# A change to a kernel

A Trainium2 kernel in raw Bass. Each change is traced through the code before it is run; then its result is given, and at the end why.

## The inputs

From the reference program:

~~~python
kernel_name = 'mk_decoder_preln_d2_seqx_r8_780c8b'
~~~

The reference program's inputs, by name, type and shape:

~~~text
x: float32 [64, 64, 128]
ctx_1024: float32 [64, 64, 128]
mask_Bx1x1xS2_ff0: float32 [64, 1, 1, 64]
L0_attn_W_qkv: float32 [128, 384]
L0_attn_b_qkv: float32 [384]
L0_attn_W_out: float32 [128, 128]
L0_attn_b_out: float32 [128]
L0_attn_w_sur: float32 [128]
L0_attn_b_sur: float32 []
L0_attn_threshold: float32 []
L0_xattn_tgt_bias: float32 [1, 1, 64, 64]
L0_xattn_src_wq: float32 [128, 128]
L0_xattn_src_bq: float32 [128]
L0_xattn_src_wk: float32 [128, 128]
L0_xattn_src_bk: float32 [128]
L0_xattn_src_wv: float32 [128, 128]
L0_xattn_src_bv: float32 [128]
L0_xattn_src_wo: float32 [128, 128]
L0_xattn_src_bo: float32 [128]
L0_xattn_tgt_wq: float32 [128, 128]
L0_xattn_tgt_bq: float32 [128]
L0_xattn_tgt_wk: float32 [128, 128]
L0_xattn_tgt_bk: float32 [128]
L0_xattn_tgt_wv: float32 [128, 128]
L0_xattn_tgt_bv: float32 [128]
L0_xattn_tgt_wo: float32 [128, 128]
L0_xattn_tgt_bo: float32 [128]
L0_xattn_lstm_w: float32 [384, 512]
L0_xattn_lstm_b: float32 [512]
L0_xattn_ffn_w1: float32 [128, 512]
L0_xattn_ffn_b1: float32 [512]
L0_xattn_ffn_w2: float32 [512, 128]
L0_xattn_ffn_b2: float32 [128]
L0_ffn_w_red: float32 [128, 16]
L0_ffn_wg: float32 [8, 16]
L0_ffn_W1: float32 [8, 128, 256]
L0_ffn_b1: float32 [8, 256]
L0_ffn_W2: float32 [8, 256, 128]
L0_ffn_b2: float32 [8, 128]
L1_attn_wq: float32 [128, 1024]
L1_attn_wk: float32 [128, 1024]
L1_attn_wv: float32 [128, 1024]
L1_attn_wo: float32 [1024, 128]
L1_attn_W1: float32 [16, 64, 64]
L1_attn_b1: float32 [16, 1, 64]
L1_attn_theta: float32 [16, 64, 1]
L1_attn_theta_bias: float32 [16, 1, 1]
L1_attn_alpha: float32 [64]
L1_attn_gamma: float32 [16, 1, 64]
L1_attn_beta: float32 [16, 1, 64]
L1_xattn_w1: float32 [128, 512]
L1_xattn_b1: float32 [512]
L1_xattn_w2: float32 [512, 128]
L1_xattn_b2: float32 [128]
L1_xattn_g1: float32 [128]
L1_xattn_beta1: float32 [128]
L1_xattn_g2: float32 [128]
L1_xattn_beta2: float32 [128]
L1_xattn_g3: float32 [128]
L1_xattn_beta3: float32 [128]
L1_ffn_gate_W: float32 [128, 8]
L1_ffn_W1: float32 [8, 128, 256]
L1_ffn_b1: float32 [8, 256]
L1_ffn_W2: float32 [8, 256, 128]
L1_ffn_b2: float32 [8, 128]
~~~

## The kernel

This version passes the check below. Parts that the changes do not touch are left out, as marked.

~~~python
import itertools
from contextlib import ExitStack
import numpy as np
import concourse.bass as bass
from concourse import mybir
F32 = mybir.dt.float32
BF16 = mybir.dt.bfloat16
ACT = mybir.ActivationFunctionType
ALU = mybir.AluOpType
AX_X = mybir.AxisListType.X
P = 128
C = 128
SEQ = 64
BATCH = 64
TOKENS = SEQ * BATCH
TILES = TOKENS // P
GT = 4
GB = 2 * GT
GN = GT * P
GROUPS = TILES // GT
# ... lines 21 to 33 left out
E = 8
EH = 256
EC = EH // P
# ... lines 37 to 41 left out
EXPERT_TILES = TILES + E - 1
# ... lines 43 to 46 left out
class Signals:
# ... lines 48 to 55 left out
    def runs(self):
        nums = sorted(s.num for s in self.made.values())
        starts = [n for n in nums if n - 1 not in nums]
        ends = [n + 1 for n in nums if n + 1 not in nums]
        return [range(a, b) for a, b in zip(starts, ends)]
# ... lines 61 to 70 left out
class Shared:
    def __init__(self, four_banks, nc, I, out, sb, tiles, pair, bank, x_all, seq_x, seq_c, arena, ident, eps5, eps6, one, x_cur,
                 ctx_cur, x_norm, lstm_wx, lstm_wh, lstm_b, ln_vector, ln_scalar, transpose_tiles):
        self.nc, self.I, self.out, self.sb, self.tiles, self.pair, self.bank = nc, I, out, sb, tiles, pair, bank
        self.x_all, self.seq_x, self.seq_c, self.arena, self.ident = x_all, seq_x, seq_c, arena, ident
        self.eps5, self.eps6, self.one, self.x_cur, self.ctx_cur, self.x_norm = eps5, eps6, one, x_cur, ctx_cur, x_norm
# ... lines 77 to 79 left out
def bcast(ap, axis, count):
    a = ap.unsqueeze(axis)
    shape = list(a.shape)
    shape[axis] = count
    return a.broadcast_to(shape)
# ... lines 85 to 90 left out
def _build(nc, I, out, whole):
    def sb(name, shape, stack=whole, dtype=F32):
        return stack.enter_context(nc.sbuf_tensor(name, shape, dtype))
# ... lines 94 to 97 left out
    def bank(i):
        return pair[i // 2][:, (i % 2) * 512:(i % 2) * 512 + 512]
    x_all = sb("x_all", [P, TILES, C])
    seq_x = sb("seq_x", [P, TOKENS])
    ident = sb("ident", [P, P])
    eps5 = sb("eps5", [P, 1])
    eps6 = sb("eps6", [P, 1])
    x_cur = sb("x_cur", [P, GT, C])
# ... lines 106 to 114 left out
    arena = sb("arena", [P, 3 * TOKENS])
    def ln_vector(e, S, tag, src, dst, affine=None):
# ... lines 117 to 123 left out
        for t in range(GT):
            nc.vector.tensor_scalar(dst[:, t, :], src[:, t, :], ln_moments[:, t, 0:1], ln_rstd[:, t:t + 1],
                                    ALU.subtract, ALU.mult).then_inc(S["ln_unit"], 1)
        if affine is not None:
            gain, shift = affine
            e.wait_ge(S["ln_unit"], GT * (n + 1))
            nc.vector.tensor_tensor(dst, dst, bcast(gain, 1, GT), ALU.mult).then_inc(S[f"{tag}_gained"], 1)
            e.wait_ge(S[f"{tag}_gained"], 1)
            nc.vector.tensor_tensor(dst, dst, bcast(shift, 1, GT), ALU.add).then_inc(S[f"{tag}_done"], 1)
# ... lines 133 to 139 left out
    def transpose_tiles(e, S, ready, ready_count, src, dst_bank, done):
        for t in range(GT):
            e.wait_ge(S[ready], ready_count(t))
            nc.tensor.transpose(dst_bank[:, t * P:(t + 1) * P], src[:, t, :], ident[:, :]).then_inc(S[done], 1)
    seq_c = arena[:, 0:TOKENS]
    lstm_wx = arena[:, TOKENS:TOKENS + 2 * GATES * C].rearrange("p (k n) -> p k n", k=2)
    m = Shared(lower, nc, I, out, sb, tiles, pair, bank, x_all, seq_x, seq_c, arena, ident, eps5, eps6, one, x_cur, ctx_cur,
# ... lines 147 to 152 stand in the diff
        phase_a(m, mem_a)
    with ExitStack() as mem_c:
        m.stack_c = mem_c
        w = phase_b(m, mem_c)
        m.c_xT = sb("c_xT", [P, GN], mem_c)
        m.h_cur = sb("h_cur", [P, GN], mem_c)
# ... lines 159 to 168 left out
def phase_a(m, stack):
    four_banks = m.four_banks
    nc, I, tiles, pair, bank, ident = m.nc, m.I, m.tiles, m.pair, m.bank, m.ident
    x_all, x_cur, ctx_cur, x_norm = m.x_all, m.x_cur, m.ctx_cur, m.x_norm
# ... lines 173 to 175 left out
    def sb(name, shape):
        return m.sb(name, shape, stack)
    w_qk = sb("w_qk", [P, 2 * C + 1])
    b_qk = sb("b_qk", [P, 2 * C + 1])
    w_v = {k: sb(f"w_v_{k}", [P, C]) for k in ("lor", "src", "tgt")}
    b_v = {k: sb(f"b_v_{k}", [P, C]) for k in ("lor", "src", "tgt")}
    w_o = {k: sb(f"w_o_{k}", [P, C]) for k in ("lor", "src", "tgt")}
# ... lines 183 to 195 left out
    x_once = sb("x_once", [P, GN])
# ... lines 197 to 202 left out
    heads = {k: (sb(f"qT_{k}", [P, GN]), sb(f"kT_{k}", [P, GB, HG, SEQ])) for k in ("lor", "src", "tgt")}
    V = {k: sb(f"V_{k}", [P, GB, PAIRS, PW]) for k in ("lor", "src", "tgt")}
    ring = {"lor": 3, "mha": 3}
# ... lines 206 to 213 left out
    room = [TOKENS + 2 * GATES * C]
# ... lines 215 to 222 left out
    oT = {k: in_arena(GN) for k in ("lor", "src", "tgt")}
# ... lines 224 to 226 left out
    with ExitStack() as sems:
        S = Signals(nc, sems)
        loads = [
# ... lines 230 to 243 left out
        for n, k in enumerate(("src", "tgt")):
            loads += [(w_v[k][:, :], I[f"L0_xattn_{k}_wv"]), (b_v[k][:, :], row(I[f"L0_xattn_{k}_bv"])),
                      (w_o[k][:, :], I[f"L0_xattn_{k}_wo"]),
                      (b_o_col[:, n:n + 1], I[f"L0_xattn_{k}_bo"].unsqueeze(1))]
            for s in "qk":
                loads += [(w_head[k + s][:, :], I[f"L0_xattn_{k}_w{s}"]),
                          (b_head[k + s][:, :], I[f"L0_xattn_{k}_b{s}"].unsqueeze(1))]
        for half in range(2):
            rows = slice(half * SEQ, half * SEQ + SEQ)
            loads += [(tgt_bias[rows, :], I["L0_xattn_tgt_bias"])]
        with nc.Block() as block:
            @block.sync
            def _(sp):
                for dst, src in loads:
                    sp.dma_start(dst, src).then_inc(S["inputs_loaded"], 16)
                sp.wait_ge(S["inputs_loaded"], 16 * len(loads))
            @block.vector
# ... lines 261 to 266 stand in the diff
                dve.wait_ge(S["V_cleared"], len(V))
                for k in V:
                    for half in range(2):
                        rows = slice(half * SEQ, half * SEQ + SEQ)
                        col = 2 * D + half
                        nc.vector.memset(V[k][rows, :, :, col:col + 1], 1.0)
                dve.wait_ge(S["head_rows"], 3)
# ... lines 274 to 276 left out
                dve.wait_ge(S["inputs_loaded"], 16 * len(loads))
# ... lines 278 to 283 left out
            def _(pool):
                nc.gpsimd.memset(ident[:, :], 0.0).then_inc(S["ident_cleared"], 1)
# ... lines 286 to 295 left out
                nc.gpsimd.affine_select(out=ident[:, :], in_=ident[:, :], compare_op=ALU.not_equal, fill=1.0,
# ... lines 297 to 310 left out
    class Units:
        def __init__(self, pre, lor, mha):
            self.pre, self.lor, self.mha = pre, lor, mha
            present = lambda order: [name for name in order if (lor if name[0] == "L" else mha)]
# ... lines 315 to 319 left out
    def place(name):
        stream = "lor" if name[0] == "L" else "mha"
# ... lines 322 to 339 left out
    def turn_tensor(e, S, U, name, half):
# ... lines 341 to 347 left out
        for p in range(4 * half, 4 * half + 4):
            tr = nc.tensor.transpose(pair[2][:, p * P:(p + 1) * P], score[stream][:, u % ring[stream], 2 * p:2 * p + 2, :],
                                     ident[:, :])
# ... lines 351 to 469 left out
        nc.gpsimd.tensor_tensor(ax, ax, score["lor"][:, u % ring["lor"], :, :], ALU.add).then_inc(S["lor_arg"], 1)
# ... lines 471 to 478 left out
    def moments_vector(e, S, tag, src):
        stats, moments, logvar, rstd = ln[tag]
        for t in range(GT):
            nc.vector.bn_stats(stats[:, t, :], src[:, t, :]).then_inc(S[f"{tag}_stats"], 1)
        for t in range(GT):
            e.wait_ge(S[f"{tag}_stats"], t + 1)
            nc.vector.bn_aggr(moments[:, t, :], stats[:, t, :]).then_inc(S[f"{tag}_moments"], 1)
    def rstd_scalar(e, S, tag):
        stats, moments, logvar, rstd = ln[tag]
        e.wait_ge(S[f"{tag}_moments"], GT)
        nc.scalar.activation(logvar[:, :], moments[:, :, 1], ACT.Ln, bias=eps5[:, 0:1]).then_inc(S[f"{tag}_logvar"], 1)
        e.wait_ge(S[f"{tag}_logvar"], 1)
        nc.scalar.activation(rstd[:, :], logvar[:, :], ACT.Exp, scale=-0.5).then_inc(S[f"{tag}_rstd"], 1)
    def unit_vector(e, S, tag, src, dst):
        stats, moments, logvar, rstd = ln[tag]
# ... lines 494 to 676 left out
        values_half_tensor(LOR_V_BANK[half], x_twice, "lor", half).then_inc(S[f"lor_v{half}"], 1)
# ... lines 678 to 684 left out
    def copy_cur_gpsimd(pool, S, U, group):
        if U.lor:
            nc.gpsimd.tensor_copy(x_cur[:, :, :], x_all[:, bass.ds(group * GT, GT), :]).then_inc(S["x_cur"], 1)
# ... lines 688 to 736 left out
            tr = nc.tensor.transpose(bank(0)[:, t * P:(t + 1) * P], o_tm["lor"][:, t, :], ident[:, :])
# ... lines 738 to 748 left out
            mm = nc.tensor.matmul(bank(1)[:, t * P:(t + 1) * P], oT["lor"][:, t * P:(t + 1) * P],
                                  w_o["lor"][:, :], start=True, stop=True)
        mm.then_inc(S["lor_y"], 1)
    def lor_add_vector(dve, S, U):
        if not U.lor:
            return
        dve.wait_ge(S["x_cur"], 1)
        dve.wait_ge(S["lor_y"], 1)
        x_flat = x_cur[:, :, :].rearrange("q t c -> q (t c)")
        nc.vector.tensor_tensor(x_flat, x_flat, bank(1), ALU.add).then_inc(S["lor_added"], 1)
        dve.wait_ge(S["lor_added"], 1)
        nc.vector.tensor_tensor(x_cur[:, :, :], x_cur[:, :, :], bcast(b_o_lor[:, :], 1, GT), ALU.add)\
            .then_inc(S["lor_added"], 1)
    def cur_moments_vector(dve, S, U):
        if U.lor:
            dve.wait_ge(S["lor_added"], 2)
            moments_vector(dve, S, "ln2", x_cur)
# ... lines 766 to 768 left out
    def cur_unit_vector(dve, S, U):
        if U.lor:
            unit_vector(dve, S, "ln2", x_cur, x_norm)
    def store_gpsimd(pool, S, U, group):
        if U.lor:
            pool.wait_ge(S["lor_added"], 2)
            nc.gpsimd.tensor_copy(x_all[:, bass.ds(group * GT, GT), :], x_cur[:, :, :])
    def normed2_tensor(pe, S, U):
        if not U.lor:
            return
        for t in range(GT):
            pe.wait_ge(S["ln2_unit"], t + 1)
            tr = nc.tensor.transpose(bank(2)[:, t * P:(t + 1) * P], x_norm[:, t, :], ident[:, :])
# ... lines 782 to 801 left out
    def tgt_q_tensor(pe, S, U):
# ... lines 803 to 805 left out
        if U.pre:
# ... lines 807 to 821 left out
    def tgt_values_tensor(pe, S, U, half):
# ... lines 823 to 825 left out
        if half == 1 and U.pre:
            pe.wait_ge(S["lor_V1"], 1)
        values_half_tensor(2 + half, xT, "tgt", half).then_inc(S[f"tgt_v{half}"], 1)
    def tgt_values_vector(dve, S, U, half):
# ... lines 830 to 832 left out
        if U.mha:
# ... lines 834 to 836 left out
    def mha_turn_tensor(pe, S, U, kind):
        if not U.mha:
# ... lines 839 to 842 left out
        for t in range(GT):
            tr = nc.tensor.transpose(bank(CONTEXT_BANK[kind])[:, t * P:(t + 1) * P], o_tm[kind][:, t, :], ident[:, :])
        tr.then_inc(S[f"{kind}_o_turned"], 1)
    def mha_turned_scalar(act, S, U, kind):
        if not U.mha:
# ... lines 848 to 850 left out
    def context_sum_tensor(pe, S, U):
        if not U.mha:
# ... lines 853 to 858 left out
    def context_sum_scalar(act, S, U, group):
        if not U.mha:
# ... lines 861 to 864 left out
    def first_stage(S, pre, lor, mha):
        U = Units(pre is not None, lor is not None, mha is not None)
        with nc.Block() as block:
            if U.lor:
                @block.sync
                def _(sp):
                    sp.dma_start(ctx_cur[:, :, :], tiles(I["ctx_1024"])[:, bass.ds(lor * GT, GT), :])\
                        .then_inc(S["ctx_loaded"], 16)
                    if U.mha:
                        sp.wait_ge(S["score_read"], U.scores["S3"] + 1)
                    for half in range(2):
# ... lines 876 to 881 stand in the diff
            def _(pe):
                scores_tensor(pe, S, U, "S0")
                scores_tensor(pe, S, U, "L0")
                scores_tensor(pe, S, U, "S1")
                turn_tensor(pe, S, U, "S0", 0)
                scores_tensor(pe, S, U, "S2")
# ... lines 888 to 955 left out
            def _(act):
# ... lines 957 to 1014 left out
                context_sum_scalar(act, S, U, mha)
# ... lines 1016 to 1080 left out
            def _(pool):
                copy_pre_gpsimd(pool, S, U, pre)
# ... lines 1083 to 1107 left out
    with ExitStack() as sems:
        S = Signals(nc, sems)
        first_stage(S, 0, None, None)
        first_stage(S, 1, 0, None)
        for g in range(GROUPS - 2):
            first_stage(S, g + 2, g + 1, g)
        first_stage(S, None, GROUPS - 1, GROUPS - 2)
        first_stage(S, None, None, GROUPS - 1)
LSTM_UNROLL = 16
FEED = 4
def phase_b(m, stack):
    nc, I, bank, seq_x, seq_c = m.nc, m.I, m.bank, m.seq_x, m.seq_c
    lstm_wx, lstm_wh, lstm_b = m.lstm_wx, m.lstm_wh, m.lstm_b
    def sb(name, shape, where=None):
        return m.sb(name, shape, where or stack)
    w = {}
    loads = []
    def load(name, shape, *parts):
        w[name] = sb(name, shape)
        for index, src in parts:
            loads.append((w[name][index], src))
# ... lines 1129 to 1135 left out
    n_hid0 = len(loads) // 2
    for tag, name in (("moe0", "L0_ffn"), ("moe1", "L1_ffn")):
        load(tag + "_w1", [P, E, EH], (all3, I[name + "_W1"].rearrange("e c h -> c e h")))
        load(tag + "_w2", [P, E * EC, C], (all3, I[name + "_W2"].rearrange("e (k p) c -> p (e k) c", p=P)))
    load("moe0_b2", [1, E * EH], (np.s_[:, :], None))
    loads[-1] = (w["moe0_b2"][:, :].rearrange("o (e h) -> o e h", e=E)[:, :, 0:C], I["L0_ffn_b2"].unsqueeze(0))
# ... lines 1142 to 1155 left out
    w["row_w1"], w["row_b"] = m.arena[:, 8192:8192 + E * EH], m.arena[0:1, 11264:11264 + TW]
    loads += [(w["row_q"], row(I["L1_attn_wq"][0:1, :])), (w["row_k"], row(I["L1_attn_wk"][0:1, :])),
              (w["row_v"], row(I["L1_attn_wv"][0:1, :])), (w["row_b"], row_of(I["L1_attn_b1"]))]
    for e in range(E):
        loads.append((w["row_w1"][:, e * EH:(e + 1) * EH], I["L0_ffn_W1"][e, 0, :].partition_broadcast(P)))
# ... lines 1161 to 1168 left out
    loads.append((w["fw_w1"], I["L1_attn_W1"].rearrange("(p two) c d -> (two c) p d", two=2)))
    with ExitStack() as mem:
        fed = sb("lstm_fed", [P, HC, FEED * BATCH], mem)
        h = sb("lstm_h", [P, BATCH], mem)
        c = sb("lstm_c", [P, BATCH], mem)
        cand = sb("lstm_cand", [P, BATCH], mem)
        sig = sb("lstm_sig", [P, GATES - 1, BATCH], mem)
# ... lines 1176 to 1184 stand in the diff
            with nc.Block() as block:
                @block.vector
# ... lines 1187 to 1193 stand in the diff
        FB = FEED * BATCH
        fed_pre = bank(6).rearrange("p (c n) -> p c n", c=2)
        fed_out = bank(7)[:, 0:FB]
        gate_homes = {1: (0, 0), 2: (1, 0), 0: (1, FB), 3: (2, 0)}
        def gate_home(j, group, at, count):
            part, col = gate_homes[j]
# ... lines 1200 to 1261 left out
        def lstm_steps(S, first, with_loads, is_last):
            feed_at = feeds(not with_loads)
            with nc.Block() as block:
                @block.tensor
                def _(pe):
                    for k in range(LSTM_UNROLL):
# ... lines 1268 to 1275 left out
                        if k in feed_at:
                            n, slot, offset = feed_at[k]
                            if slot == 0 and offset >= 0:
                                pe.wait_ge(S["h_stored"], offset + FEED)
                                if with_loads and offset == 0:
                                    pe.wait_ge(arriving["hid0_loaded"], 16 * n_hid0)
                            feed_tensor(pe, S, n, slot, first + offset)
                @block.vector
                def _(dve):
                    for k in range(LSTM_UNROLL):
# ... lines 1286 to 1301 left out
                        if k in feed_at:
                            n, slot, offset = feed_at[k]
                            if with_loads and slot == 0 and offset == 0:
                                dve.wait_ge(arriving["hid0_loaded"], 16 * n_hid0)
                            feed_vector(dve, S, n, slot, first + offset)
                @block.scalar
                def _(act):
                    nc.scalar.preload_act_table(ACT.Sigmoid)
                    def gate(k, j, func, dst, done, ready):
                        act.wait_ge(S["gates"], GATES * k + ready)
                        nc.scalar.activation(dst, gate_home(j, k // FEED, k % FEED * BATCH, BATCH), func,
# ... lines 1313 to 1323 left out
                        pool.wait_ge(S["h"], k + 1)
                        nc.gpsimd.tensor_copy(seq_x[:, bass.ds((first + k) * BATCH, BATCH)], h[:, :])\
                            .then_inc(S["h_stored"], 1)
                if with_loads:
                    @block.sync
                    def _(sp):
                        for dst, src in loads[:n_hid0]:
# ... lines 1331 to 1338 stand in the diff
            project_first(S)
            lstm_steps(S, 0, True, False)
            for i in range(1, SEQ // LSTM_UNROLL - 1):
                lstm_steps(S, i * LSTM_UNROLL, False, False)
            lstm_steps(S, SEQ - LSTM_UNROLL, False, True)
            feed_last(S)
# ... lines 1345 to 1351 stand in the diff
                        ("fw_qo", [P, C]), ("fw_rates", [P, 2 * H]), ("token_eta", [P, 1]), ("route", [P, E]),
                        ("next_slot", [P, E]), ("first_slot", [P, E]), ("tile_steps", [P, E * TILES]), ("tile_index", [1, EXPERT_TILES]),
                        ("up_to", [P, E, E]), ("one_row", [1, P]), ("score", [P, TILES])):
        w[name] = sb(name, shape)
    for name, shape in (("ones", [P, P]), ("ident_bf16", [P, P]), ("cw_parts", [P, GT, PARTS, 32]),
                        ("sel", [PART_ROWS, E, P]), ("earlier", [P, P]), ("hot", [P, GROUPS, GT, E])):
        w[name] = m.sb(name, shape, stack, BF16)
    for name, shape in (("slot", [P, TILES]), ("packed_slot", [P, TILES]), ("tile_map", [1, 2 * EXPERT_TILES])):
        w[name] = m.sb(name, shape, stack, mybir.dt.int32)
    return w
def prepare_c(m, w):
    nc, I, pair, bank, ident = m.nc, m.I, m.pair, m.bank, m.ident
    with ExitStack() as mem, ExitStack() as sems:
        S = Signals(nc, sems)
        def sb(name, shape, dtype=F32):
            return m.sb(name, shape, mem, dtype)
# ... lines 1368 to 1380 left out
        counts_i = sb("counts_i", [P, E + E * TILES + EXPERT_TILES])
# ... lines 1382 to 1385 left out
        steps_i = counts_i[:, E:E + E * TILES]
        tile_i = counts_i[0:1, E + E * TILES:]
        with nc.Block() as block:
# ... lines 1389 to 1396 left out
            def _(pe):
                pe.wait_ge(S["k_less"], 1)
                for p in range(PAIRS):
                    tr = nc.tensor.transpose(pair[0][:, p * P:(p + 1) * P], w["fw_k"][:, p * P:(p + 1) * P], ident[:, :])
                tr.then_inc(S["wk_turned"], 1)
                pe.wait_ge(S["q_less"], 1)
                for p in range(PAIRS):
                    tr = nc.tensor.transpose(pair[1][:, p * P:(p + 1) * P], w["fw_q"][:, p * P:(p + 1) * P], ident[:, :])
# ... lines 1405 to 1407 left out
                for dst, src, done in ((2, wkT, "wk_w1"), (3, wqT, "wq_w1")):
                    for h in range(H):
                        rows = slice(TD * (h % 2), TD * (h % 2) + TD)
                        mm = nc.tensor.matmul(bank(2 * dst + h % 2)[:, (h // 2) * TD:(h // 2 + 1) * TD], src[rows, h // 2, :],
# ... lines 1412 to 1429 left out
                nc.tensor.transpose(bank(0)[0:RED, 128:128 + E], w["wg"][:, :], ident[0:E, 0:E])\
# ... lines 1431 to 1463 left out
            def _(dve):
# ... lines 1465 to 1499 left out
                for n, (dst, src) in enumerate(((w["fw_z"], pair[2]), (w["fw_zq"], pair[3])), start=1):
                    nc.vector.tensor_tensor(in_pairs(by_head(dst[:, :])), by_bank(src),
# ... lines 1502 to 1540 left out
            def _(pool):
# ... lines 1542 to 1550 left out
                nc.gpsimd.iota(as_int(base_i), pattern=[[TOKENS, E]], base=0, channel_multiplier=0).then_inc(S["counted"], 1)
                pool.wait_ge(S["counted"], 1)
                nc.gpsimd.iota(as_int(steps_i), pattern=[[TOKENS, E], [P, TILES]], base=0, channel_multiplier=0)\
                    .then_inc(S["counted"], 1)
                pool.wait_ge(S["counted"], 2)
                nc.gpsimd.iota(as_int(tile_i), pattern=[[1, EXPERT_TILES]], base=0, channel_multiplier=0)\
# ... lines 1557 to 1571 left out
                nc.gpsimd.memset(sel[:, :, :], 0.0).then_inc(S["cleared"], 1)
                nc.gpsimd.memset(w["block_mask"][:, :], NEG).then_inc(S["cleared"], 1)
                pool.wait_ge(S["cleared"], 2)
# ... lines 1575 to 1582 left out
                nc.gpsimd.tensor_copy(w["ident_bf16"][:, :], ident[:, :])
                for half in range(2):
                    if half == 1:
                        pool.wait_ge(S["cleared"], 3)
                    rows = slice(half * SEQ, (half + 1) * SEQ)
                    nc.gpsimd.memset(w["block_mask"][rows, rows], 0.0).then_inc(S["cleared"], 1)
                pool.wait_ge(S["cleared"], 4)
# ... lines 1590 to 1592 left out
def route(m, w):
    nc, pair, bank, ident, arena = m.nc, m.pair, m.bank, m.ident, m.arena
    x_all, lower, upper = m.x_all, m.four_banks, m.upper_banks
    dense_T = m.seq_x[:, :].rearrange("c (s b) -> c b s", s=SEQ)
    routed, expert_rows = m.routed, m.expert_rows
    def part(at, *dims):
        flat = arena[:, at:at + int(np.prod(dims))]
        if len(dims) == 1:
# ... lines 1601 to 1627 stand in the diff
    choice = lambda n: cw[:, n * GT:(n + 1) * GT, :]
    hot = w["hot"]
    score, slot = w["score"], w["slot"]
    TURN_BANKS, UNIT_BANKS, LOGIT_BANK, RANK_BANK, TOTAL_BANK = (0, 1), (2, 3), 4, 5, 6
    real = lambda g: 0 <= g < GROUPS
    tile_real = lambda j: 0 <= j < EXPERT_TILES
    rows_sent = m.indirect
    with ExitStack() as sems:
        S = Signals(nc, sems)
# ... lines 1637 to 1643 left out
        def hidden_turn_tensor(pe, g):
# ... lines 1645 to 1649 left out
            for t in range(GT):
                tr = nc.tensor.transpose(bank(TURN_BANKS[g % 2])[:, t * P:(t + 1) * P], hid_cur[:, g % 2, t * P:(t + 1) * P],
                                         ident[:, :])
            tr.then_inc(S["hid_turned"], 1)
        def added_vector(dve, g):
# ... lines 1655 to 1660 left out
            for t in range(GT):
                nc.vector.bn_stats(stats[:, t, :], tiles_of(g)[:, t, :]).then_inc(S["stats"], 1)
            for t in range(GT):
                dve.wait_ge(S["stats"], GT * g + t + 1)
                nc.vector.bn_aggr(moments[:, t, :], stats[:, t, :]).then_inc(S["moments"], 1)
        def rstd_scalar(act, g):
            if not real(g):
                return
            act.wait_ge(S["moments"], GT * (g + 1))
            nc.scalar.activation(logvar, moments[:, :, 1], ACT.Ln, bias=m.eps5[:, 0:1]).then_inc(S["logvar"], 1)
            act.wait_ge(S["logvar"], g + 1)
            if g >= 1:
                act.wait_ge(S["unit"], GT * g)
            nc.scalar.activation(rstd, logvar, ACT.Exp, scale=-0.5).then_inc(S["rstd"], 1)
        def unit_vector(dve, g):
            if not real(g):
                return
            if g >= NORM_RING:
                dve.wait_ge(rows_sent[f"scattered{g % NORM_RING}"], 16 * GT * (g // NORM_RING))
                dve.wait_ge(S["unit_turned"], g - NORM_RING + 1)
            dve.wait_ge(S["rstd"], g + 1)
            for t in range(GT):
                nc.vector.tensor_scalar(units_of(g)[:, t, 1:], tiles_of(g)[:, t, 1:], moments[:, t, 0:1], rstd[:, t:t + 1],
                                        ALU.subtract, ALU.mult).then_inc(S["unit"], 1)
        def unit_turn_tensor(pe, g):
# ... lines 1686 to 1691 left out
            for t in range(GT):
                pe.wait_ge(S["unit"], GT * g + t + 1)
                tr = nc.tensor.transpose(bank(UNIT_BANKS[g % 2])[:, t * P:(t + 1) * P], units_of(g)[:, t, :], ident[:, :])
# ... lines 1695 to 1712 left out
        def best_vector(dve, g):
# ... lines 1714 to 1721 left out
            nc.vector.tensor_reduce(cw_s[:, 0], choice(0), AX_X, ALU.max).then_inc(S["top"], 1)
            dve.wait_ge(S["top"], g + 1)
            nc.vector.tensor_tensor(choice(1), choice(0), bcast(cw_s[:, 0], 2, E), ALU.is_equal).then_inc(S["tied"], 1)
            nc.vector.tensor_tensor(choice(2), choice(0), bcast(cw_s[:, 0], 2, E), ALU.subtract).then_inc(S["less_max"], 1)
# ... lines 1726 to 1728 left out
            nc.vector.tensor_reduce(cw_s[:, 1], choice(1), AX_X, ALU.max).then_inc(S["key"], 1)
            dve.wait_ge(S["key"], g + 1)
            nc.vector.tensor_tensor(hot[:, g], choice(1), bcast(cw_s[:, 1], 2, E), ALU.is_equal).then_inc(S["hot"], 1)
# ... lines 1732 to 1755 left out
        def places_vector(dve, g):
# ... lines 1757 to 1759 left out
            nc.vector.tensor_reduce(cw_s[:, 2], choice(3), AX_X, ALU.add).then_inc(S["gate_sum"], 1)
# ... lines 1761 to 1770 left out
            nc.vector.reciprocal(score[:, g * GT:(g + 1) * GT], cw_s[:, 2])
            dve.wait_ge(S["place_own"], g + 1)
            nc.vector.tensor_reduce(slot_f[:, g * GT:(g + 1) * GT], choice(4), AX_X, ALU.add).then_inc(S["slot_f"], 1)
            dve.wait_ge(S["slot_f"], g + 1)
            nc.vector.tensor_copy(slot[:, g * GT:(g + 1) * GT], slot_f[:, g * GT:(g + 1) * GT]).then_inc(S["slot"], 1)
        def scatter_gpsimd(pool, g):
# ... lines 1777 to 1782 stand in the diff
                                             units_of(g)[:, t, :], None).then_inc(rows_sent[f"scattered{g % NORM_RING}"], 16)
        def tile_map_vector(dve):
            by_expert = steps.rearrange("q (e r) -> q e r", e=E)
            tiles, upto = counts[:, 0:E], counts[:, E:2 * E]
            at = reached.rearrange("q (j e) -> q j e", e=E)
            n = EXPERT_TILES
            expert, past, start, weights = (ends[:, k * n:(k + 1) * n] for k in range(4))
            dve.wait_ge(S["next_slot"], GROUPS)
            nc.vector.tensor_tensor(by_expert, bcast(w["next_slot"][:, :], 2, TILES),
# ... lines 1792 to 1795 left out
            nc.vector.tensor_tensor(before.rearrange("q (e f) -> q e f", e=E), bcast(tiles, 1, E), w["up_to"][:, :, :], ALU.mult)\
                .then_inc(S["map"], 1)
            dve.wait_ge(S["map"], 3)
            nc.vector.tensor_reduce(upto, before.rearrange("q (e f) -> q e f", e=E), AX_X, ALU.add).then_inc(S["map"], 1)
# ... lines 1800 to 1804 left out
            nc.vector.tensor_scalar(weights, expert, float(E - 1), float(EH), ALU.min, ALU.mult).then_inc(S["weights"], 1)
# ... lines 1806 to 1815 left out
            nc.vector.scalar_tensor_tensor(out=start, in0=expert, scalar=float(TOKENS), in1=past, op0=ALU.mult, op1=ALU.add)\
                .then_inc(S["map"], 1)
            dve.wait_ge(S["map"], 11)
            nc.vector.tensor_copy(w["tile_map"][:, 0:n], start).then_inc(S["tile_rows"], 1)
        def packed_slots_vector(dve):
            tiles, upto, less = counts[:, 0:E], counts[:, E:2 * E], counts[:, 2 * E:3 * E]
# ... lines 1822 to 1826 left out
            nc.vector.tensor_tensor(own_shift, hot[:, :, :, :].rearrange("q g t e -> q (g t) e"), bcast(less, 1, TILES), ALU.mult)\
                .then_inc(S["packed"], 1)
            dve.wait_ge(S["packed"], 3)
            nc.vector.tensor_reduce(shift, own_shift, AX_X, ALU.add).then_inc(S["packed"], 1)
            dve.wait_ge(S["packed"], 4)
            nc.vector.tensor_tensor(shift, shift, slot_f, ALU.add).then_inc(S["packed"], 1)
            dve.wait_ge(S["packed"], 5)
            nc.vector.tensor_copy(w["packed_slot"][:, :], shift)
        def tile_rows(sp, j):
            first = sp.value_load(w["tile_map"][0:1, j:j + 1], min_val=0, max_val=(E + 1) * TOKENS - P)
            return bass.ds(first, P)
# ... lines 1838 to 1846 stand in the diff
            sp.wait_ge(S["ys"], j + 1)
            sp.dma_start(expert_rows[j * P:(j + 1) * P, :], ys[:, j % TILE_RING, :])\
                .then_inc(S[f"ys_stored{j % TILE_RING}"], 16)
# ... lines 1850 to 1859 stand in the diff
            dve.wait_ge(S["xs_turned"], j + 1)
            if j >= 2:
                dve.wait_ge(S["tile_pre"], j - 1)
            nc.vector.tensor_copy(xsT[:, j % 2, :], bank(j % 2)[:, 0:P]).then_inc(S["xsT"], 1)
        def tile_weights(pe, j):
            return pe.value_load(w["tile_map"][0:1, EXPERT_TILES + j:EXPERT_TILES + j + 1], min_val=0, max_val=(E - 1) * EH)
        def tile_in_tensor(pe, j, at):
            if not tile_real(j):
                return
            pe.wait_ge(S["xsT"], j + 1)
            if j >= 2:
                pe.wait_ge(S["hid"], j - 1)
            nc.tensor.matmul(bank(2 + j % 2)[:, 0:EH], xsT[:, j % 2, :],
                             w["moe0_w1"][:, :, :].rearrange("c e h -> c (e h)")[:, bass.ds(at, EH)], start=True, stop=True)\
                .then_inc(S["tile_pre"], 1)
        def tile_gelu_scalar(act, j):
# ... lines 1876 to 1880 left out
            nc.scalar.activation(hid[:, j % 2, :], bank(2 + j % 2)[:, 0:EH], ACT.Gelu).then_inc(S["hid"], 1)
        def tile_back_tensor(pe, j):
            if not tile_real(j):
                return
            pe.wait_ge(S["hid"], j + 1)
            if j >= 2:
                pe.wait_ge(S["hidT"], j - 1)
            for c in range(EC):
                tr = nc.tensor.transpose(bank(4 + j % 2)[:, c * P:(c + 1) * P], hid[:, j % 2, c * P:(c + 1) * P], ident[:, :])
            tr.then_inc(S["hid_back"], 1)
        def tile_back_vector(dve, j):
# ... lines 1892 to 1896 left out
            nc.vector.tensor_copy(hidT[:, j % 2, :], bank(4 + j % 2)[:, 0:EH]).then_inc(S["hidT"], 1)
        def tile_out_tensor(pe, j, at):
            if not tile_real(j):
                return
            pe.wait_ge(S["hidT"], j + 1)
            if j >= 2:
                pe.wait_ge(S["ys"], j - 1)
# ... lines 1904 to 1906 left out
            for c in range(EC):
                mm = nc.tensor.matmul(out, hidT[:, j % 2, c * P:(c + 1) * P], w2[:, bass.ds(at + c * C, C)],
                                      start=False, stop=(c == EC - 1))
            mm.then_inc(S["tile_out"], 1)
        def tile_out_scalar(act, j):
# ... lines 1912 to 1914 left out
            if j >= TILE_RING:
                act.wait_ge(S[f"ys_stored{j % TILE_RING}"], 16 * (j // TILE_RING))
            nc.scalar.activation(ys[:, j % TILE_RING, :], bank(6 + j % 2)[:, 0:C], ACT.Copy).then_inc(S["ys"], 1)
        with nc.Block() as block:
            @block.sync
            def _(sp):
# ... lines 1921 to 1928 stand in the diff
            @block.tensor
            def _(pe):
                for g in range(GROUPS + 1):
                    hidden_turn_tensor(pe, g)
                    places_tensor(pe, g - 1)
                    unit_turn_tensor(pe, g)
# ... lines 1935 to 1937 left out
                for j in range(-1, EXPERT_TILES + 2):
# ... lines 1939 to 1945 left out
            def _(act):
                nc.scalar.preload_act_table_set(LN_AND_EXP)
                for g in range(GROUPS + 1):
# ... lines 1949 to 1952 left out
                for j in range(EXPERT_TILES + 2):
# ... lines 1954 to 1956 left out
            def _(dve):
                nc.vector.memset(unit[:, :, 0:1], 1.0).then_inc(S["ones_set"], 1)
                for g in range(GROUPS + 1):
# ... lines 1960 to 1964 left out
                for j in range(EXPERT_TILES + 2):
# ... lines 1966 to 1970 left out
            def _(pool):
                pool.wait_ge(S["ones_set"], 1)
                for g in range(-1, GROUPS + 1):
# ... lines 1974 to 1976 left out
def fast(m, w):
    nc, pair, bank, ident, arena = m.nc, m.pair, m.bank, m.ident, m.arena
    x_all, upper, expert_rows = m.x_all, m.upper_banks, m.expert_rows
    part = lambda src, at, ring, n: src[:, at:at + ring * n].rearrange("q (r n) -> q r n", r=ring)
# ... lines 1981 to 1997 left out
    HEADS = (("fw_q", qT, 0), ("fw_q", qT, 1), ("fw_k", kT, 0), ("fw_k", kT, 1))
# ... lines 1999 to 2002 left out
    real = lambda n: 0 <= n < TILES
    upto = lambda n: min(n, TILES)
    rows_got = m.indirect
    with ExitStack() as sems:
        S = Signals(nc, sems)
# ... lines 2008 to 2044 left out
        def normed_turn_tensor(pe, n):
# ... lines 2046 to 2054 left out
            nc.tensor.transpose(small_bank[:, LN_COLS], x_norm[:, n % RING, :], ident[:, :]).then_inc(S["ln_turned"], 1)
# ... lines 2056 to 2077 left out
        def rate_vector(dve, n):
# ... lines 2079 to 2082 left out
            dve.wait_ge(S["rstd"], n + 1)
# ... lines 2084 to 2115 left out
        def z_rstd_scalar(act, n):
# ... lines 2117 to 2121 left out
            nc.scalar.activation(of(n, RSTD), of(n, LOG), ACT.Exp, scale=-0.5).then_inc(S["rstd"], 1)
        def z_unit_vector(dve, n):
            if not real(n):
                return
            dve.wait_ge(S["rstd"], n + 1)
# ... lines 2127 to 2173 left out
        def head_tensor(pe, n, j):
            name, dst, half = HEADS[j]
# ... lines 2176 to 2204 left out
        def head_scalar(act, n, j):
            if not real(n):
                return
            name, dst, half = HEADS[j]
# ... lines 2209 to 2368 left out
def phase_c(m, w):
    nc, I, tiles, pair, bank, ident, arena = m.nc, m.I, m.tiles, m.pair, m.bank, m.ident, m.arena
    x_all, x_cur, ctx_cur, x_norm = m.x_all, m.x_cur, m.ctx_cur, m.x_norm
    ln_vector, ln_scalar, transpose_tiles = m.ln_vector, m.ln_scalar, m.transpose_tiles
    x_flat = x_cur[:, :, :].rearrange("q t c -> q (t c)")
    def part(at, n):
        return arena[:, at:at + n]
# ... lines 2376 to 2385 left out
    cw = m.sb("choice", [P, 10, GT, E], m.stack_c)
    cw_s = m.sb("choice_small", [P, 10, GT], m.stack_c)
# ... lines 2388 to 2408 left out
    def lnT_scalar(act, S, tag, dst=None, b=7):
        act.wait_ge(S[f"{tag}_turned"], S.at(f"{tag}_turned", GT))
        nc.scalar.activation(xT[:, :] if dst is None else dst, bank(b), ACT.Copy).then_inc(S[f"{tag}_T"], 1)
# ... lines 2412 to 2512 left out
    def two_choices_vector(dve, S):
# ... lines 2514 to 2518 left out
        nc.vector.tensor_tensor(cw[:, 8], cw[:, 3], cw[:, 7], ALU.add).then_inc(S["choose"], 1)
        dve.wait_ge(S["choose"], S.at("choose", 1))
        nc.vector.tensor_tensor(cw[:, 8], cw[:, 8], cw[:, 5], ALU.mult).then_inc(S["choose"], 1)
# ... lines 2522 to 2525 left out
        nc.vector.tensor_reduce(cw_s[:, 6], cw[:, 8], AX_X, ALU.add).then_inc(S["choose"], 1)
        dve.wait_ge(S["choose"], S.at("choose", 4))
        nc.vector.tensor_scalar(cw_s[:, 7], cw_s[:, 6], 1e-8, None, ALU.add).then_inc(S["choose"], 1)
        dve.wait_ge(S["choose"], S.at("choose", 5))
        nc.vector.reciprocal(cw_s[:, 8], cw_s[:, 7]).then_inc(S["choose"], 1)
# ... lines 2531 to 2542 left out
    def gate_sum_vector(dve, S, tag):
        dve.wait_ge(S[f"{tag}_exp"], S.at(f"{tag}_exp", 1))
        nc.vector.tensor_reduce(cw_s[:, 2], cw[:, 5], AX_X, ALU.add).then_inc(S[f"{tag}_gate"], 1)
        dve.wait_ge(S[f"{tag}_gate"], S.at(f"{tag}_gate", 1))
        nc.vector.reciprocal(cw_s[:, 3], cw_s[:, 2]).then_inc(S[f"{tag}_gate"], 1)
        dve.wait_ge(S[f"{tag}_gate"], S.at(f"{tag}_gate", 2))
    def gate_exps_scalar(act, S, tag):
        act.wait_ge(S[f"{tag}_less_max"], S.at(f"{tag}_less_max", 1))
        nc.scalar.activation(cw[:, 5], cw[:, 4], ACT.Exp).then_inc(S[f"{tag}_exp"], 1)
# ... lines 2552 to 2597 left out
    def second_stage(S, front, mid, back):
# ... lines 2599 to 2648 left out
        def scaled_vector(dve, e, c):
# ... lines 2650 to 2653 left out
            hid = plan.hid[:, e % plan.ring, c, :]
            nc.vector.tensor_tensor(hid, hid, bank(ROW_BANK), ALU.mult).then_inc(S["moe1_scaled"], 1)
# ... lines 2656 to 2669 left out
        def unit_vector(dve):
            if has_back:
# ... lines 2672 to 2674 left out
                nc.vector.tensor_tensor(result, x_cur[:, :, :], x_norm[:, :, :], ALU.add).then_inc(S["unit_added"], 1)
# ... lines 2676 to 2681 left out
        def moments(dve, here, tag, src, ready, count):
            if not here:
                return
            stats, mean_var, logvar, rs = ln2[tag]
            dve.wait_ge(S[ready], S.at(ready, count))
            for t in range(GT):
                nc.vector.bn_stats(stats[:, t, :], src[:, t, :]).then_inc(S[f"{tag}_stats"], 1)
            for t in range(GT):
                dve.wait_ge(S[f"{tag}_stats"], S.at(f"{tag}_stats", t + 1))
                nc.vector.bn_aggr(mean_var[:, t, :], stats[:, t, :]).then_inc(S[f"{tag}_moments"], 1)
        def rstd(act, here, tag):
            if not here:
                return
            stats, mean_var, logvar, rs = ln2[tag]
            act.wait_ge(S[f"{tag}_moments"], S.at(f"{tag}_moments", GT))
            nc.scalar.activation(logvar[:, :], mean_var[:, :, 1], ACT.Ln, bias=m.eps5[:, 0:1]).then_inc(S[f"{tag}_logvar"], 1)
            act.wait_ge(S[f"{tag}_logvar"], S.at(f"{tag}_logvar", 1))
            nc.scalar.activation(rs[:, :], logvar[:, :], ACT.Exp, scale=-0.5).then_inc(S[f"{tag}_rstd"], 1)
        def unit(dve, here, tag, src, dst):
            if not here:
                return
            stats, mean_var, logvar, rs = ln2[tag]
# ... lines 2704 to 2707 left out
        def affine(dve, here, tag, n, src, dst):
# ... lines 2709 to 2713 left out
            nc.vector.tensor_tensor(dst, src, bcast(w[f"ln_b{n}"][:, :], 1, GT), ALU.add).then_inc(S[f"{tag}_done"], 1)
# ... lines 2715 to 2723 left out
        def turned(act, here, tag, dst, b, read=None):
# ... lines 2725 to 2729 left out
            nc.scalar.activation(dst, bank(b), ACT.Copy).then_inc(S[f"{tag}_T"], 1)
# ... lines 2731 to 2843 left out
        def stream_sum_vector(dve):
# ... lines 2845 to 2850 left out
            nc.vector.tensor_tensor(x_cur[:, :, :], x_mid, y_out, ALU.add).then_inc(S["x5"], 1)
# ... lines 2852 to 3127 left out
~~~

## The check

Each version is built for the chip and then run in the instruction-level simulator with its race detector on. The run must end, and the outputs must be finite and agree with the reference within bounds. A version can fail by a data race, a semaphore race, a deadlock, NaN or inf, wrong values, a read of memory that it has not written, or a refusal by the build. The simulator fills memory that was never written with NaN and refuses most reads of bytes that still belong to an earlier tile. The race detector takes semaphore waits and drains, with what follows from them, as order. Queue order serves between TensorE's matmuls and transposes, except in the row-tile case below; on another engine it does not order a compute instruction's write after an earlier compute instruction's read, whatever the distance. It also counts as data races, when nothing orders them, two engines on one PSUM bank and 32-partition quadrant, reads included; two matmuls from different row tiles of one tiling mode into one bank and quadrant; and two Pool instructions in which different Q7 cores both read or both write the same 16 partitions, the cores being counted from each operand's start partition. A wait on an engine's compute instruction covers its earlier compute instructions. Most reads of SBUF or PSUM bytes last written under another tensor's name are refused, padding included.

## Change 1, to the kernel above

~~~diff
--- before.py
+++ after.py
@@ -147,6 +147,7 @@
                x_norm, lstm_wx, lstm_wh, lstm_b, ln_vector, ln_scalar, transpose_tiles)
     m.upper_banks = upper
     m.indirect = Signals(nc, whole)
+    m.zero_row = sb("zero_row", [P, C])
     m.routed = nc.dram_tensor("routed_rows", [(E + 1) * TOKENS, C], F32).ap()
     m.expert_rows = nc.dram_tensor("expert_rows", [EXPERT_TILES * P, C], F32).ap()
     with ExitStack() as mem_a:
@@ -261,6 +262,7 @@
             def _(dve):
                 nc.vector.memset(eps5[:, :], 1e-5)
                 nc.vector.memset(eps6[:, :], 1e-6)
+                nc.vector.memset(m.zero_row[:, :], 0.0)
                 nc.vector.memset(one[:, :], 1.0)
                 for k in V:
                     nc.vector.memset(V[k][:, :, :, :], 0.0).then_inc(S["V_cleared"], 1)
@@ -876,6 +878,10 @@
                         sp.dma_start(src_cur[half * SEQ:(half + 1) * SEQ, :, :],
                                      masks[half][bass.ds(lor * GT, GT), :].partition_broadcast(SEQ))\
                             .then_inc(S["mask_loaded"], 16)
+                    if pre is not None or mha is not None and mha == GROUPS - 2:
+                        region = E if pre is None else pre
+                        sp.dma_start(m.routed[region * TOKENS:(region + 1) * TOKENS, :].rearrange("(q r) c -> q r c", q=P),
+                                     bcast(m.zero_row[:, :], 1, TILES)).then_inc(m.indirect["rows_cleared"], 16)
                     sp.wait_ge(S["ctx_loaded"], 16)
                     sp.wait_ge(S["mask_loaded"], 32)
             @block.tensor
@@ -1176,9 +1182,6 @@
         kept = sb("lstm_kept", [P, BATCH], mem)
         new = sb("lstm_new", [P, BATCH], mem)
         c_tanh = sb("lstm_c_tanh", [P, BATCH], mem)
-        zero_rows = bcast(m.x_cur[:, :, :].rearrange("q t c -> q (t c)"), 1, TILES // GT)
-        routed_regions = [m.routed[e * TOKENS:(e + 1) * TOKENS, :].rearrange("(q r) c -> q (r c)", q=P)
-                          .rearrange("q (k n) -> q k n", n=GN) for e in range(E + 1)]
         arriving = Signals(nc, mem)
         with ExitStack() as sems:
             S = Signals(nc, sems)
@@ -1187,7 +1190,6 @@
                 def _(dve):
                     for tag in ("moe0", "moe1"):
                         nc.vector.memset(w[tag + "_b2"][:, :], 0.0).then_inc(S["cleared"], 1)
-                    nc.vector.memset(m.x_cur[:, :, :], 0.0).then_inc(S["cleared"], 1)
                     nc.vector.memset(h[:, :], 0.0).then_inc(S["cleared"], 1)
                     nc.vector.memset(c[:, :], 0.0).then_inc(S["cleared"], 1)
             finish_phase(nc, S)
@@ -1331,8 +1333,6 @@
                             sp.dma_start(dst, src).then_inc(arriving["hid0_loaded"], 16)
                         for dst, src in loads[n_hid0:]:
                             sp.dma_start(dst, src).then_inc(arriving["weights_loaded"], 16)
-                        for dst in routed_regions:
-                            sp.dma_start(dst, zero_rows).then_inc(arriving["weights_loaded"], 16)
             finish_phase(nc, S)
         with ExitStack() as sems:
             S = Signals(nc, sems)
@@ -1345,7 +1345,7 @@
         with nc.Block() as block:
             @block.sync
             def _(sp):
-                sp.wait_ge(arriving["weights_loaded"], 16 * (len(loads) - n_hid0 + len(routed_regions)))
+                sp.wait_ge(arriving["weights_loaded"], 16 * (len(loads) - n_hid0))
         finish_phase(nc, arriving)
     for name, shape in (("wg_nT", [RED, E]), ("rank", [P, E]), ("block_mask", [P, P]),
                         ("causal_mask", [P, P]), ("fw_z", [P, TW]), ("fw_zq", [P, TW]), ("fw_go", [P, PAIRS, C]),
@@ -1601,27 +1601,27 @@
             return flat
         names = "abc"[:len(dims)]
         return flat.rearrange(f"q ({' '.join(names)}) -> q {' '.join(names)}", **dict(zip(names, dims)))
-    NORM_RING, TILE_RING = 3, 4
+    NORM_RING, TILE_RING, ROW_RING, ROWS_AHEAD = 3, 4, 8, 6
     unit = part(0, NORM_RING * GT, C)
     unitT = part(1536, 2, GN)
     hid_cur = part(2560, 2, GN)
-    xs = part(4096, TILE_RING, C)
-    xsT = part(4608, 2, P)
-    hid = part(4864, 2, EH)
-    hidT = part(5376, 2, EH)
-    ys = part(5888, TILE_RING, C)
-    cw = part(6400, 5 * GT, E)
-    cw_s = part(6560, 4, GT)
-    slot_f = part(6576, TILES)
-    stats, moments = part(6608, GT, 6), part(6632, GT, 2)
-    logvar, rstd = part(6640, GT), part(6644, GT)
-    steps = part(6656, E * TILES)
-    reached = part(6912, EXPERT_TILES * E)[0:1]
-    ends = part(7232, 6 * EXPERT_TILES)[0:1]
-    counts = part(7480, 4 * E)
-    before = part(7520, E * E)
-    own_shift = part(7584, TILES, E)
-    shift = part(7840, TILES)
+    xs = part(4096, ROW_RING, C)
+    xsT = part(5120, 2, P)
+    hid = part(5376, 2, EH)
+    hidT = part(5888, 2, EH)
+    ys = part(6400, TILE_RING, C)
+    cw = part(6912, 5 * GT, E)
+    cw_s = part(7072, 4, GT)
+    slot_f = part(7088, TILES)
+    stats, moments = part(7120, GT, 6), part(7144, GT, 2)
+    logvar, rstd = part(7152, GT), part(7156, GT)
+    steps = part(7168, E * TILES)
+    reached = part(7424, EXPERT_TILES * E)[0:1]
+    ends = part(7744, 4 * EXPERT_TILES)[0:1]
+    counts = part(7904, 3 * E)
+    before = part(7936, E * E)
+    own_shift = part(8000, TILES, E)
+    shift = part(8256, TILES)
     by_tile = lambda ap: ap.rearrange("q (t c) -> q t c", t=GT)
     tiles_of = lambda g: x_all[:, g * GT:(g + 1) * GT, :]
     units_of = lambda g: unit[:, (g % NORM_RING) * GT:(g % NORM_RING + 1) * GT, :]
@@ -1777,6 +1777,8 @@
             if not real(g):
                 return
             pool.wait_ge(S["slot"], g + 1)
+            if g == 0:
+                pool.wait_ge(rows_sent["rows_cleared"], 16 * (E + 1))
             pool.wait_ge(S["unit"], GT * (g + 1))
             for t in range(GT):
                 nc.gpsimd.indirect_dma_start(routed, bass.IndirectOffsetOnAxis(slot[:, g * GT + t:g * GT + t + 1], 0),
@@ -1838,9 +1840,9 @@
         def tile_load_sync(sp, j):
             if not tile_real(j):
                 return
-            if j >= TILE_RING:
-                sp.wait_ge(S["xs_turned"], j - TILE_RING + 1)
-            sp.dma_start(xs[:, j % TILE_RING, :], routed[tile_rows(sp, j), :]).then_inc(S[f"xs{j % TILE_RING}"], 16)
+            if j >= ROW_RING:
+                sp.wait_ge(S["xs_turned"], j - ROW_RING + 1)
+            sp.dma_start(xs[:, j % ROW_RING, :], routed[tile_rows(sp, j), :]).then_inc(S[f"xs{j % ROW_RING}"], 16)
         def tile_store_sync(sp, j):
             if not tile_real(j):
                 return
@@ -1850,10 +1852,10 @@
         def tile_turn_tensor(pe, j):
             if not tile_real(j):
                 return
-            pe.wait_ge(S[f"xs{j % TILE_RING}"], 16 * (j // TILE_RING + 1))
+            pe.wait_ge(S[f"xs{j % ROW_RING}"], 16 * (j // ROW_RING + 1))
             if j >= 2:
                 pe.wait_ge(S["xsT"], j - 1)
-            nc.tensor.transpose(bank(j % 2)[:, 0:P], xs[:, j % TILE_RING, :], ident[:, :]).then_inc(S["xs_turned"], 1)
+            nc.tensor.transpose(bank(j % 2)[:, 0:P], xs[:, j % ROW_RING, :], ident[:, :]).then_inc(S["xs_turned"], 1)
         def tile_turned_vector(dve, j):
             if not tile_real(j):
                 return
@@ -1921,8 +1923,8 @@
                 for n in range(NORM_RING):
                     sp.wait_ge(rows_sent[f"scattered{n}"], 16 * GT * len(range(n, GROUPS, NORM_RING)))
                 sp.wait_ge(S["tile_rows"], 1)
-                for j in range(-3, EXPERT_TILES):
-                    tile_load_sync(sp, j + 3)
+                for j in range(-ROWS_AHEAD, EXPERT_TILES):
+                    tile_load_sync(sp, j + ROWS_AHEAD)
                     tile_store_sync(sp, j)
                 for n in range(TILE_RING):
                     sp.wait_ge(S[f"ys_stored{n}"], 16 * len(range(n, EXPERT_TILES, TILE_RING)))
~~~

### Trace

1. The hunks in order.
 - (a) `_build`: adds `m.zero_row`, [128,128] fp32, 512 bytes per partition, held in `whole`.
 - (b) Phase A setup, vector: adds `memset(m.zero_row, 0.0)`.
 - (c) `first_stage`, sync: adds a DMA of zeros to one region of `routed`, incrementing `m.indirect["rows_cleared"]` by 16.
 - (d) Phase B: `zero_rows` and `routed_regions` go.
 - (e) Phase B setup: the memset of `x_cur` goes.
 - (f) Sync of `lstm_steps`: the region DMAs go.
 - (g) The `weights_loaded` wait falls by `16 * len(routed_regions)`.
 - (h) `route`: adds `ROW_RING` 8 and `ROWS_AHEAD` 6, and the arena offsets from 4096 up are redrawn.
 - (i) `scatter_gpsimd`: adds a wait for `rows_cleared` at `16 * (E + 1)` when g is 0.
 - (j) `tile_load_sync` and `tile_turn_tensor` use slots and semaphores modulo 8.
 - (k) The sync loop starts at -6.

2. Hunks a and b. Who writes `zero_row` before the clearing DMA reads it? The vector memset covers all 128 columns on 128 partitions in the setup block, beside `eps5`. The clearing DMAs are issued in later `nc.Block()` bodies. No printed semaphore joins them, so the order rests on the block's end, whose code is not printed. `eps5`, also written without an increment, is read in `rstd_scalar` in later blocks too, but there behind a wait on VectorE's moments. No later printed line writes `zero_row`. The memset operand is an ordinary fp32 SBUF tile, legal for VectorE.

3. Hunk c, shapes. The destination `m.routed[region*4096:(region+1)*4096, :]` viewed as "(q r) c -> q r c" with q=128 gives [128,32,128]. The source `bcast(m.zero_row[:, :], 1, TILES)` gives [128,32,128]. The step of 0 is on the source, and a source may repeat. The destination names each element once. The highest region is E = 8, ending at row 9*4096 = 36864, which equals `(E + 1) * TOKENS`. Shapes and bounds hold.

4. Hunk c, count. TOKENS = 64*64 = 4096, TILES = 32, GT = 4, GROUPS = 8, E = 8. Does every value 0..8 of region get a DMA? The new lines sit in `def _(sp)` under `if U.lor:`, and U.lor is `lor is not None`. By hand over the calls:
 - `first_stage(S, 0, None, None)`: pre 0, lor None. U.lor is False, so no sync body is emitted and nothing is cleared.
 - `first_stage(S, 1, 0, None)`: lor 0 counts as not None. Region 1 is cleared, giving 16.
 - g = 0: (2, 1, 0), region 2, giving 32.
 - g = 3: (5, 4, 3), region 5, giving 80.
 - g = 5, the last trip of range(6): (7, 6, 5), region 7, giving 112.
 - `first_stage(S, None, 7, 6)`: pre None, mha 6 == GROUPS - 2. Region E = 8, giving 128.
 - `first_stage(S, None, None, 7)`: lor None, no sync body.
 The total is eight DMAs and a final value of 128. Region 0 gets none, because the only call with pre 0 has no lor.

5. Does some other line raise `rows_cleared`? The name is new in this diff, and the only increment is the one in hunk c. The old region DMAs are deleted in hunk f and counted on another semaphore. A clear of `m.indirect` by an unseen line could only lower the value.

6. Hunk i. `scatter_gpsimd` at g = 0 runs `pool.wait_ge(rows_sent["rows_cleared"], 16 * (E + 1))`, which is 144, with `rows_sent = m.indirect`. Is the branch reached? `real(0)` is true, and the printed Pool body loops over `range(-1, GROUPS + 1)`, with its calls left out. The scatter at g = 0 must be among them, because sync waits for `scattered{n}` at `16 * GT * len(range(n, GROUPS, NORM_RING))`, which is 192 for n = 0. The semaphore stands at 128 for ever, and Pool stops.

7. What follows. `scattered0` stays at 0. Sync waits for `scattered0` at 192, which never comes. The route block cannot end. This holds on every schedule.

8. Hunks d to g. The removed DMAs numbered E + 1 = 9, and the wait drops by exactly `len(routed_regions)` = 9, so `weights_loaded` balances. The removed `x_cur` memset was one increment on `S["cleared"]`. No printed wait in that block counts it.

9. Hunk h, offsets:
 - xs 4096+1024 = 5120; xsT to 5376; hid to 5888; hidT to 6400; ys to 6912.
 - cw +160 = 7072; cw_s to 7088; slot_f to 7120; stats to 7144; moments to 7152; logvar to 7156; rstd to 7160.
 - steps 7168 to 7424; reached +312 = 7736; ends 7744+156 = 7900; counts 7904+24 = 7928; before 7936 to 8000.
 - own_shift to 8256; shift to 8288.
 None of these overlap each other. The four quarters of `ends` and the three slices of `counts` that are printed fit. However, own_shift and shift now pass 8192, where `w["row_w1"]` = `arena[:, 8192:10240]` begins. Its readers are left out, so whether it is dead by then is undecided.

10. Hunks j and k. On sync, load j+6 comes before store j. Load 8 falls at j = 2 and waits `xs_turned >= 1`, after store 1 already waited `ys >= 2`. The last load, 38, waits `xs_turned >= 31` at j = 32. Slot 0 is reused by load 8 with the turn waiting `xs0 >= 32`, and the increments on each slot are separated by the turn. This ring would neither race nor stall by itself.

11. Weighing. Everything before `route` runs on the printed lines: the clearing DMAs write `routed` long before any reader, and their shared semaphore is waited on only for its total. The overlap past 8192 is only possible. The shortfall of 128 against 144 is certain and stops the first scatter, before stale or unwritten region 0 rows could be read. The forecast is a hang in the route block.

Verdict before the run: it deadlocks (chance of passing: 3 in 100).

### Result

The version deadlocked.

~~~text
DeadlockException: Deadlock detected!
simulate(): machine quiescent with 15 timeline(s) still parked — deadlock:
  Core 0: PL is stuck at I-15560 (EventSemaphore, just before kernel.py:1784): rows_cleared (Sem139) is 128 and must be >= 144. Everything found on this core that adds to it has run; SP I-7705 (DMACopy, kernel.py:883) is the last in program order.
  Core 0: PE is stuck at I-12927 (E
~~~

## Trying a fix

Steps 4 and 6 found this: Pool's `rows_cleared` wait needs 144, and the message shows 128 with nothing left to add. Region 0 lacks its DMA. The repair must supply that clear, not lower the count; stages with `lor` already have a sync body, so regions can follow `lor`.

~~~diff
--- before.py
+++ after.py
@@ -879,6 +879,5 @@
                                      masks[half][bass.ds(lor * GT, GT), :].partition_broadcast(SEQ))\
                             .then_inc(S["mask_loaded"], 16)
-                    if pre is not None or mha is not None and mha == GROUPS - 2:
-                        region = E if pre is None else pre
+                    for region in ((lor,) if pre is not None else (lor, E)):
                         sp.dma_start(m.routed[region * TOKENS:(region + 1) * TOKENS, :].rearrange("(q r) c -> q r c", q=P),
                                      bcast(m.zero_row[:, :], 1, TILES)).then_inc(m.indirect["rows_cleared"], 16)
~~~

Stages with `lor` 0 to 6 clear one region each, and the stage with `lor` 7 clears 7 and E: nine DMAs, 144. Destinations are disjoint, all come after the setup block's memset, and only the total is waited on. No space is added. The remaining risk is what the hang hid: `own_shift` and `shift` reach past 8192 into `row_w1`, whose readers likely sit in `prepare_c`, before `route`. The ring of eight looks sound. Chance of passing: 88 in 100.

The patched version passed the check.

The pass confirms that the ninth clear was what the wait lacked; the patched version was not run on a chip. It cures the fault: region 0 is now zeroed as well as counted, with no wait added or lowered. Of the change nothing is given up; regions 1 to 7 are each issued one stage later. Placing the `row_w1` readers in `prepare_c` was a guess at left-out lines; the pass reports no clash there.

## Why change 1 failed

The wait counts one increment for each of the `E + 1` regions, so each region needs a call that both meets the condition and emits the sync body; the code itself sets that rule. Before the change, the loop over `routed_regions` issued every clear in one body, and the wait used `len(routed_regions)`. A chip would be harmed too: the Trainium skill's page "Debugging Trainium Hangs" names an unsatisfiable semaphore wait as a cause of hangs.

The trace in hindsight. The forecast was right. Steps 4 and 6 decided it, and both hold. Step 6 placed the Pool call of `scatter_gpsimd` among left-out lines, inferring it from the sync wait of 16 * 4 * 3 = 192 on `scattered0`; the message confirms that Pool reached the wait.

Step 2 rested on the unprinted block end for the order between the `zero_row` memset and the DMAs, and step 9 left open whether `own_shift` and `shift`, reaching 8288, meet live bytes of `row_w1` from 8192. The deadlock comes before those arena uses and does not settle that. The patched version keeps the memset and the arena offsets unchanged and passed, so the check found no fault in either.

To carry over. When work counted by a fixed total is moved into a pipelined stage's body, go through every call, prologue and epilogue included, and check that each item of the work has a call that both meets the new line's condition and emits the block around it; then compare the increments with the wait.
